# A change to a kernel

A Trainium2 kernel in raw Bass. Each change is traced through the code before it is run; then its result is given, and at the end why.

## The inputs

From the reference program:

~~~python
kernel_name = 'mk_gnn_ffn_d2_gnn_r8_39edf8'
~~~

The reference program's inputs, by name, type and shape:

~~~text
x: float32 [6250, 256]
src: int32 [106250]
dst: int32 [106250]
edge_attr3_1x1: float32 [106250, 1, 1]
L0_gnn_W: float32 [256, 256]
L0_gnn_w_att_src: float32 [1, 4, 64]
L0_gnn_w_att_dst: float32 [1, 4, 64]
L0_ffn_gamma: float32 [256]
L0_ffn_beta: float32 [256]
L0_ffn_Wr: float32 [256, 8]
L0_ffn_br: float32 [8]
L0_ffn_W1: float32 [8, 256, 512]
L0_ffn_b1: float32 [8, 512]
L0_ffn_W2: float32 [8, 512, 256]
L0_ffn_b2: float32 [8, 256]
L1_gnn_W: float32 [256, 256]
L1_gnn_attn_l: float32 [8, 32]
L1_gnn_attn_r: float32 [8, 32]
L1_ffn_Wr: float32 [256, 8]
L1_ffn_br: float32 [8]
L1_ffn_W1: float32 [8, 256, 512]
L1_ffn_b1: float32 [8, 512]
L1_ffn_W2: float32 [8, 512, 256]
L1_ffn_b2: float32 [8, 256]
L1_ffn_gamma: float32 [256]
L1_ffn_beta: float32 [256]
~~~

## The kernel

This version passes the check below. Parts that the changes do not touch are left out, as marked.

~~~python
import concourse.bass as bass
from concourse import mybir
import math
from contextlib import ExitStack, contextmanager
F32 = mybir.dt.float32
BF16 = mybir.dt.bfloat16
F32R = mybir.dt.float32r
I32 = mybir.dt.int32
U32 = mybir.dt.uint32
ALU = mybir.AluOpType
ACT = mybir.ActivationFunctionType
AX = mybir.AxisListType
ENGINE = mybir.EngineType
N = 6250
D = 256
NE = 106250
P = 128
KD = D // P
# ... lines 19 to 22 left out
TB = 125
NB = -(-N // P)
# ... lines 25 to 27 left out
PADN = N + P
NSLOT = 4
AHEAD = 3
G = 104
GT = TILES // G
GTOK = 2 * TB
NG = N // GTOK
E = 8
HID = 512
KH = HID // P
# ... lines 38 to 41 left out
GROUP = 4
# ... lines 43 to 50 left out
ROWS_OF_TILE = 256
SUB = ROWS_OF_TILE // P
NT = (2 * N + E * (ROWS_OF_TILE - 1)) // ROWS_OF_TILE
MOST = -(-N // ROWS_OF_TILE)
REGION = (MOST + 1) * ROWS_OF_TILE
PASSES = ((0, 0), (0, 1), (1, 0))
HEADS = (4, 8)
SBUF_END = 229344
AT_NODES = 24704
AT_W1 = AT_NODES + 20480
AT_W2 = AT_W1 + 4 * E * KD * HID
AT_XP = AT_W2 + 4 * E * KH * D
# ... lines 63 to 81 left out
class Kernel:
# ... lines 83 to 86 left out
    def sem(self, name):
        if name not in self.sems:
            self.sems[name] = self.nc.alloc_semaphore(name=name)
        return self.sems[name]
    def sb(self, name, shape, dt=F32):
        return self.stack.enter_context(self.nc.sbuf_tensor(name, shape, dt))
    def at(self, name, offset, shape, dt=F32):
        return self.nc.alloc_sbuf_tensor_at(name, shape, dt, offset=self.arena + offset)
# ... lines 95 to 102 left out
    def phase(self):
        outer = self.stack
        with ExitStack() as self.stack:
            yield
        self.stack = outer
def emit(nc, a):
# ... lines 109 to 115 stand in the diff
        k.part = k.sb("part", [P, 1])
        k.ones = k.sb("ones", [P, 1])
        k.eps = k.sb("eps", [P, 1])
        k.seg = k.dram("seg_start_penalty", [TILES, P])
        k.segr = k.dram("seg_end_penalty", [TILES, P])
        k.reld = k.dram("rel_rows", [TILES, P], BF16)
# ... lines 122 to 130 left out
        k.yab = k.dram("yab", [1 + 2 * N + ROWS_OF_TILE, D])
# ... lines 132 to 140 left out
        with k.phase():
            k.arena = -(-(SBUF_END - k.nc.sbuf_bytes_remaining) // 32) * 32
            k.srcE = k.sb("srcE1", [P, TILES], I32)
            k.relE = k.sb("relE1", [P, TILES])
            k.n0 = k.sb("n0_1", [1, TILES], I32)
            k.single_row = k.sb("single_row1", [1, TILES])
            k.first_row = k.sb("first_row1", [1, TILES])
            with k.phase():
# ... lines 149 to 154 stand in the diff
                k.zero = k.sb("zero", [P, 1])
                k.blank = k.sb("blank", [P, SUB, D + 1])
                k.expert = k.sb("f0expert", [1, NT], I32)
                k.tile_row = k.sb("f0tile_row", [1, NT], I32)
                k.stage(middle)
# ... lines 160 to 165 left out
def view(words, at, *dims):
    names = "abcde"[:len(dims)]
    part = words[:, at:at + math.prod(dims)]
    return part.rearrange(f"p ({' '.join(names)}) -> p {' '.join(names)}", **dict(zip(names, dims)))
def rows_of(ap, row):
    return ap[bass.ds(row, ROWS), :].rearrange("(b p) d -> p b d", p=TB)
def row_groups(count, size=None):
    size = size or GROUP
    whole, tail = divmod(count, P)
    groups = [(i * P, min(size, whole - i), 0) for i in range(0, whole, size)]
# ... lines 176 to 183 left out
def begin(k):
    nc, a, H = k.nc, k.a, HEADS[0]
    x = a["x"]
    W = D + 2 * H
    S = lambda name: k.sem(f"begin_{name}")
# ... lines 189 to 193 left out
    k.edst = k.dram("edst0", [PADN, 3 * H], BF16)
    with k.phase():
# ... lines 196 to 219 left out
        psT = [k.ps[:, u, 0:KD * P].rearrange("p (h n) -> p h n", h=KD) for u in range(3)]
        psO = [k.ps[:, 3 + u, 0:W] for u in range(3)]
        psW = k.ps[:, 6, 0:512].rearrange("p (h n) -> p h n", h=KD)
        psA = k.ps[:, 7, 0:KD * 2 * H].rearrange("p (h n) -> p h n", h=KD)
        view = lambda ap: ap.rearrange("(g p) e -> p g e", p=G)
        loads = [(dT[:, :, :], view(a["dst_t"])), (prevT[:, :, :], view(a["dst_prev_t"])),
                 (nextT[:, :, :], view(a["dst_next_t"])), (dE[:, :], a["dst_e"]),
# ... lines 227 to 230 left out
        with nc.Block() as block:
            @block.sync
            def _(sp):
# ... lines 234 to 262 left out
                for g in range(NGRP):
# ... lines 264 to 267 left out
                    if g == NGRP - 5:
                        sp.wait_ge(S("step"), PREP)
                        sp.dma_start(view(k.seg), pen[:, :, :]).then_inc(S("kept"), 16)
                        sp.dma_start(view(k.segr), penr[:, :, :]).then_inc(S("kept"), 16)
                        sp.dma_start(view(k.reld), relT[:, :, :]).then_inc(S("kept"), 16)
# ... lines 273 to 286 left out
            def _(dve):
# ... lines 288 to 296 left out
                    dve.sem_inc(S("pause"), 1)
# ... lines 298 to 301 left out
                    dve.sem_inc(S("pause"), 1)
# ... lines 303 to 310 left out
                def rows(g):
                    u = g % XRING
                    dve.wait_ge(S("rstd"), g + 1)
                    dve.sem_inc(S("pause"), 1)
                    for b, n in blocks(g):
                        nc.vector.tensor_scalar(xb[0:n, u, b, :], xb[0:n, u, b, :], mv[0:n, u, b, 0:1], mv[0:n, u, b, 1:2],
                                                ALU.subtract, ALU.mult).then_inc(S("normed"), 1)
# ... lines 318 to 356 left out
            def _(pe):
# ... lines 358 to 368 left out
                def size(m):
# ... lines 370 to 378 left out
                    pe.sem_inc(S("pause"), 1)
# ... lines 380 to 387 left out
                    pe.sem_inc(S("pause"), 1)
# ... lines 389 to 398 left out
            def _(pool):
                nc.gpsimd.memset(k.acc[:, :, :], 0.0).then_inc(S("cleared"), 1)
                pool.wait_ge(S("zpad"), 1)
                pool.dma_start(k.edst[N:PADN, :], zpad[:, :]).then_inc(S("pad"), 16)
                for g, (row, full, tail) in enumerate(groups):
# ... lines 404 to 409 left out
                    pool.sem_inc(S("pause"), 1)
                    nc.gpsimd.tensor_copy(parts[0:n, u, 0:count, 0, :], value).then_inc(S("part0"), 1)
                    pool.wait_ge(S("part0"), g + 1)
                    nc.gpsimd.tensor_tensor(rest[0:n, u, 0:count, 0, :], value, parts[0:n, u, 0:count, 0, :], ALU.subtract).then_inc(S("rest0"), 1)
# ... lines 414 to 416 left out
                    nc.gpsimd.tensor_tensor(rest[0:n, u, 0:count, 1, :], rest[0:n, u, 0:count, 0, :], parts[0:n, u, 0:count, 1, :], ALU.subtract).then_inc(S("rest1"), 1)
# ... lines 418 to 420 left out
                pool.wait_ge(S("cleared"), 1)
            @block.scalar
            def _(act):
# ... lines 424 to 429 left out
                def size(m):
# ... lines 431 to 433 left out
                def turned(m):
# ... lines 435 to 438 left out
                    nc.scalar.copy(xt[:, m % 3, :, 0:n], psT[m % 3][:, :, 0:n]).then_inc(S("xt"), 1)
                def product(m):
# ... lines 441 to 445 left out
                    nc.scalar.copy(tb[0:n, u, b, :], psO[m % 3][0:n, :]).then_inc(S("row"), 1)
# ... lines 447 to 456 left out
def norm_stats(k, dve, tag, x, stats, mv, out, n):
    for b in range(x.shape[1]):
        last = k.nc.vector.bn_stats(stats[:, b, :], x[:, b, :])
    last.then_inc(k.sem(tag + "_stats"), 1)
def norm_var(k, dve, tag, x, stats, mv, out, n):
    dve.wait_ge(k.sem(tag + "_stats"), n)
    dve.sem_inc(k.sem(tag + "_pause"), 1)
    for b in range(x.shape[1]):
        last = k.nc.vector.bn_aggr(mv[:, b, :], stats[:, b, :])
    last.then_inc(k.sem(tag + "_var"), 1)
def norm_root(k, dve, tag, x, stats, mv, out, n):
    dve.wait_ge(k.sem(tag + "_root"), n)
    dve.sem_inc(k.sem(tag + "_pause"), 1)
    k.nc.vector.reciprocal(mv[:, :, 1:2], mv[:, :, 1:2]).then_inc(k.sem(tag + "_rstd"), 1)
def norm_rows(k, dve, tag, x, stats, mv, out, n, each=None, between=None):
    dve.wait_ge(k.sem(tag + "_rstd"), n)
    for b in range(x.shape[1]):
        last = k.nc.vector.tensor_scalar(out[:, b, :], x[:, b, :], mv[:, b, 0:1], mv[:, b, 1:2], ALU.subtract, ALU.mult)
# ... lines 475 to 484 left out
def root_step(k, tag, act, mv, n):
    act.wait_ge(k.sem(tag + "_var"), n)
    k.nc.scalar.activation(mv[:, :, 1:2], mv[:, :, 1:2], ACT.Sqrt, bias=k.eps[0:TB, :]).then_inc(k.sem(tag + "_root"), 1)
def table1(k):
    nc, a, H = k.nc, k.a, HEADS[1]
    W = D + 2 * H
    S = lambda name: k.sem(f"tab_{name}")
# ... lines 492 to 520 left out
    def rows_of_group(ap, g, at=0):
# ... lines 522 to 535 left out
    def first_x(sp):
        sp.wait_ge(k.sem("ex_up"), 2 * NT)
        for g in range(XRING):
            load_x(sp, g)
    def sync(sp):
# ... lines 541 to 553 left out
        sp.wait_ge(k.sem("ex_w1p"), NT)
# ... lines 555 to 570 left out
    def vector(dve):
        nc.vector.memset(zpad[:, :], 0.0).then_inc(S("zpad"), 1)
        def sums(g):
            u = g % XRING
            dve.wait_ge(S(f"x{u}"), 48 * (g // XRING + 1))
            dve.sem_inc(S("pause"), 1)
            for j in range(2):
# ... lines 578 to 580 left out
                last.then_inc(S("half" if j == 0 else "sum"), 1)
                dve.wait_ge(S("half" if j == 0 else "sum"), g + 1)
                dve.sem_inc(S("pause"), 1)
# ... lines 584 to 589 left out
            dve.sem_inc(S("pause"), 1)
# ... lines 591 to 593 left out
        def rows(g):
# ... lines 595 to 600 left out
            dve.sem_inc(S("pause"), 1)
            for b in range(count):
                nc.vector.tensor_scalar(xn[0:n, g % TRING, b, :], xb[0:n, u, b, :], mv[0:n, u, b, 0:1], mv[0:n, u, b, 1:2],
                                        ALU.subtract, ALU.mult).then_inc(S("normed"), 1)
# ... lines 605 to 620 left out
    def tensor(pe):
        pe.wait_ge(S("w"), 32)
        pe.wait_ge(k.sem("ex_evicted"), NT)
# ... lines 624 to 639 left out
            pe.sem_inc(S("pause"), 1)
# ... lines 641 to 649 left out
            pe.sem_inc(S("pause"), 1)
# ... lines 651 to 659 left out
    def gpsimd(pool):
        pool.wait_ge(S("zpad"), 1)
        pool.dma_start(k.edst[N:PADN, :], zpad[:, :]).then_inc(S("pad"), 16)
        for g in range(NGRP):
# ... lines 664 to 668 left out
            pool.sem_inc(S("pause"), 1)
            nc.gpsimd.tensor_copy(parts[0:n, u, 0:count, 0, :], value).then_inc(S("part0"), 1)
            pool.wait_ge(S("part0"), g + 1)
            nc.gpsimd.tensor_tensor(rest[0:n, u, 0:count, 0, :], value, parts[0:n, u, 0:count, 0, :], ALU.subtract).then_inc(S("rest0"), 1)
# ... lines 673 to 675 left out
            nc.gpsimd.tensor_tensor(rest[0:n, u, 0:count, 1, :], rest[0:n, u, 0:count, 0, :], parts[0:n, u, 0:count, 1, :], ALU.subtract).then_inc(S("rest1"), 1)
# ... lines 677 to 679 left out
    def scalar(act):
# ... lines 681 to 684 left out
        def turned(m):
# ... lines 686 to 690 left out
            nc.scalar.copy(xt[:, m % 3, :, 0:n], psT[m % 3][:, :, 0:n]).then_inc(S("xt"), 1)
        def product(m):
            g, b = block_of[m]
            n, u = sizes[g][b], g % TRING
            act.wait_ge(S("product"), m + 1)
            if b == 0 and g >= TRING:
                act.wait_ge(S(f"stored{u}"), 32 * (g // TRING))
            nc.scalar.copy(tb[0:n, u, b, :], psO[m % 3][0:n, :]).then_inc(S("row"), 1)
# ... lines 699 to 705 stand in the diff
            if b == 0 and g + 2 < NGRP:
                root(g + 2)
            turned(m)
            clear(m)
            if m:
# ... lines 711 to 713 left out
def edges(k, layer):
    nc, a, H = k.nc, k.a, HEADS[layer]
# ... lines 716 to 719 left out
    S = lambda name: k.sem(f"edge{layer}_{name}")
    with k.phase():
# ... lines 722 to 749 left out
        ps = k.ps
        psX, psR, psA, psF = ps[0:R, 4, 0:P], ps[:, 5, 0:R], ps[:, 6, 0:R], ps[:, 7, 0:3]
        psCol, psCol2 = ps[0:R, 4, 256:257], ps[0:R, 4, 258:259]
        psFwd, psBack = ps[0:1, 5, P:P + FLAT], ps[0:1, 5, 320:320 + FLAT]
        flat = lambda ap: ap.rearrange("o (h j) -> o h j", h=H)
        hj = lambda ap: ap.rearrange("p (h j) -> p h j", h=H)
        aggr = [ps[:, q, 0:3 * P].rearrange("p (s n) -> p s n", s=3) for q in range(NSLOT)]
        with nc.Block() as block:
            @block.gpsimd
            def _(pool):
                for c in range(CHUNKS):
# ... lines 761 to 764 left out
                    for j in range(CH):
                        row = k.srcE[:, c * CH + j:c * CH + j + 1].bitcast(U32)
                        nc.gpsimd.indirect_dma_start(
                            g[:, u, j, :], None, k.rows, bass.IndirectOffsetOnAxis(ap=row, axis=0),
# ... lines 769 to 772 left out
            def _(sp):
                def load(c, i, u, used=True):
                    _, at0 = nc.values_load_multi_w_load_instructions(
                        k.n0[0:1, bass.ds(c * CH, CH)], engines=[ENGINE.SP], min_val=0, max_val=N - 1,
                        skip_runtime_bounds_check_because="destinations are nodes, clamped at zero on the chip")
# ... lines 778 to 781 left out
                    sem = S(f"loaded{u}")
                    sp.dma_start(relrow[:, u, :].rearrange("p (o n) -> p o n", o=1),
                                 k.reld[bass.ds(rows, CH), :].rearrange("(o t) e -> o (t e)", o=1).rearrange("(z o) n -> z o n", z=1).to_broadcast([P, 1, CH * P])).then_inc(sem, 16)
                    for h in range(H):
                        sp.dma_start(pen[h * CH:(h + 1) * CH, u, :], k.seg[bass.ds(rows, CH), :]).then_inc(sem, 16)
                        sp.dma_start(penr[h * CH:(h + 1) * CH, u, :], k.segr[bass.ds(rows, CH), :]).then_inc(sem, 16)
                    for j in range(CH):
                        sp.dma_start(edw[:, u, j, :], k.edst[bass.ds(at0[j], P), :]).then_inc(sem, 16)
# ... lines 790 to 794 left out
            def act_scores(act, c, i, u):
                n = c + 1
                def first():
                    gathered(act, c, i, u)
                    act.wait_ge(S("zz0"), n)
                    nc.scalar.copy(hj(esrc[:, :]), g[:, u, :, D:W].rearrange("p j h -> p h j")).then_inc(S("esrc"), 1)
                def small():
                    nc.scalar.copy(relc[:, u, :], k.relE[:, bass.ds(c * CH, CH)]).then_inc(S("relc"), 1)
                    nc.scalar.copy(flat(cpen[:, 0:FLAT])[:, :, 1:CH + 1],
                                   k.single_row[0:1, bass.ds(c * CH, CH)].rearrange("o (z j) -> o z j", z=1).to_broadcast([1, H, CH])).then_inc(S("cpen"), 1)
                def expand():
                    act.wait_ge(S("expanded"), n * 4 + 4)
                    act.wait_ge(S("ce"), n * CE - (CE - 1))
                    nc.scalar.copy(hj(ad[:, :]), psA.rearrange("p (j h) -> p h j", h=H)).then_inc(S("ad"), 1)
                def exps():
                    act.wait_ge(S("diff"), n + 1)
                    nc.scalar.activation(wt[:, u, :], dd[:, :], ACT.Exp).then_inc(S("exp"), 1)
                def factor():
# ... lines 813 to 815 left out
                    nc.scalar.activation(frow[:, D:D + H], ce[:, 1, :], ACT.Exp).then_inc(S("frow"), 1)
# ... lines 817 to 821 left out
                    pe.sem_inc(S("pause"), 1)
# ... lines 823 to 856 left out
            def dve_scores(dve, c, i, u):
                n = c + 1
                scan = nc.vector.tensor_tensor_scan
                def one_hot():
                    loaded(dve, i, u)
                    dve.wait_ge(S("expanded"), n * 4)
                    dve.sem_inc(S("pause"), 1)
                    nc.vector.tensor_scalar(pt[:, :], relrow[:, u, :], k.part[:, :], None, ALU.is_equal).then_inc(S("pt"), 1)
# ... lines 865 to 905 left out
                def diff():
# ... lines 907 to 909 left out
                    nc.vector.tensor_tensor(dd[:, :], ll[:, 0, :], ll[:, 1, :], ALU.subtract).then_inc(S("diff"), 1)
# ... lines 911 to 946 left out
            def message_of(dve, c, u, j):
                nc.vector.tensor_tensor(msg[:, j % NSLOT, :].rearrange("p (h d) -> p h d", h=H), g[:, u, j, 0:D].rearrange("p (h d) -> p h d", h=H),
                                        weight(u, j).to_broadcast([P, H, DH]), ALU.mult).then_inc(S("msg_dve"), 1)
# ... lines 950 to 1013 left out
            def _(dve):
                for q in range(NSLOT):
                    nc.vector.memset(ps[:, q, :], 0.0).then_inc(S("added"), 1)
# ... lines 1017 to 1060 left out
def dispatch(k):
    nc, a, H = k.nc, k.a, HEADS[0]
    DH = D // H
    S = lambda name: k.sem(f"n0_{name}")
# ... lines 1065 to 1089 left out
    before = k.sb("n0before", [P, P], BF16)
# ... lines 1091 to 1102 left out
    ps = k.ps
    psX = [ps[:, q, 0:D + H] for q in range(4)]
    psY = [ps[:, 4 + q, 0:KD * P].rearrange("p (h n) -> p h n", h=KD) for q in range(2)]
# ... lines 1106 to 1113 left out
    def sync(sp):
# ... lines 1115 to 1131 left out
        for g in range(NGRP):
# ... lines 1133 to 1137 left out
            if 3 <= g < 3 + E:
                e = g - 3
                sp.dma_start(k.w1[:, e, :, :], a["L0_ffn_W1"][e].rearrange("(h p) n -> p h n", p=P)).then_inc(S("w"), 16)
                sp.dma_start(k.w2[:, e, :, :], a["L0_ffn_W2"][e].rearrange("(c p) n -> p c n", p=P)).then_inc(S("w"), 16)
# ... lines 1142 to 1151 left out
    def tensor(pe):
        def turn_in(g, b):
# ... lines 1154 to 1159 left out
            nc.tensor.transpose(psX[m % 4][0:n, D:D + H], k.acc[0:H, KD, row:row + n], k.ident[0:H, 0:H]).then_inc(S("turned_in"), 1)
# ... lines 1161 to 1165 left out
            pe.sem_inc(S("pause"), 1)
# ... lines 1167 to 1174 left out
            pe.sem_inc(S("pause"), 1)
# ... lines 1176 to 1198 left out
    def scalar(act):
# ... lines 1200 to 1208 left out
        def rows_again(g, b):
            uy, n, m, nb = g % Y0RING, sizes[g][b], first_block[g] + b, len(sizes[g])
            act.wait_ge(S("y"), m + 1)
            if b == 0:
                nc.scalar.copy(y[0:n, uy, 0:nb, :, D], dest[0:n, m:m + nb, :]).then_inc(S("dest"), 1)
            nc.scalar.copy(y[0:n, uy, b, 1, 0:D], y[0:n, uy, b, 0, 0:D]).then_inc(S("y_again"), 1)
# ... lines 1215 to 1223 left out
        def logit(g):
# ... lines 1225 to 1228 left out
            nc.scalar.copy(logits[0:n, g % 2, 0:nb, :], psL[g % 2][0:n, 0:nb, :]).then_inc(S("logit"), 1)
# ... lines 1230 to 1244 left out
            pool.sem_inc(S("pause"), 1)
# ... lines 1246 to 1250 left out
    def vector(dve):
# ... lines 1252 to 1260 left out
            dve.sem_inc(S("pause"), 1)
# ... lines 1262 to 1272 left out
            dve.sem_inc(S("pause"), 1)
# ... lines 1274 to 1276 left out
        def normalise(g, b):
# ... lines 1278 to 1284 left out
            dve.sem_inc(S("pause"), 1)
            nc.vector.tensor_scalar(y[0:n, uy, b, 0, 0:D], xb[0:n, u, b, :], mv[0:n, u, b, 0:1], mv[0:n, u, b, 1:2],
                                    ALU.subtract, ALU.mult).then_inc(S("y"), 1)
        def route_steps(g):
# ... lines 1289 to 1292 left out
            def bias():
                dve.wait_ge(S("logit"), g + 1)
                nc.vector.tensor_tensor(mine, mine, br[0:n, :, :].to_broadcast([n, nb, E]), ALU.add).then_inc(S("biased"), 1)
            def largest():
                dve.wait_ge(S("biased"), g + 1)
                dve.sem_inc(S("pause"), 1)
# ... lines 1299 to 1303 left out
                dve.sem_inc(S("pause"), 1)
# ... lines 1305 to 1313 left out
                dve.sem_inc(S("pause"), 1)
# ... lines 1315 to 1320 left out
            def slots():
                dve.wait_ge(S("counted"), g + 1)
                dve.wait_ge(S("run"), g + 1)
                nc.vector.tensor_tensor(slot[0:n, 0:nb, :], psC[u][0:n, 0:nb, :], k.run[0:n, :, :].to_broadcast([n, nb, E]), ALU.add).then_inc(S("slot"), 1)
            def pick():
                dve.wait_ge(S("slot"), g + 1)
                dve.sem_inc(S("pause"), 1)
# ... lines 1328 to 1333 left out
                dve.sem_inc(S("pause"), 1)
# ... lines 1335 to 1342 left out
        nc.vector.memset(k.zero[:, :], 0.0).then_inc(S("made"), 1)
# ... lines 1344 to 1348 left out
        for s in range(SUB):
            nc.vector.tensor_scalar(k.blank[:, s, D:D + 1], k.part[:, :], float(1 + 2 * N + s * P), None, ALU.add).then_inc(S("made"), 1)
        nc.vector.tensor_scalar(before[:, :], k.iota[:, :], k.part[:, :], None, ALU.is_gt).then_inc(S("made"), 1)
        nc.vector.tensor_scalar(dest[:, :, 1], k.iota[:, 0:NB], float(P), k.part[:, :], ALU.mult, ALU.add).then_inc(S("dest_made"), 1)
# ... lines 1353 to 1356 left out
        dve.wait_ge(S("made"), 8 + SUB)
# ... lines 1358 to 1377 left out
def nodes1(k):
    nc, H = k.nc, HEADS[1]
    DH = D // H
    S = lambda name: k.sem(f"n1_{name}")
# ... lines 1382 to 1387 left out
    size = lambda m: sizes[block_of[m][0]][block_of[m][1]]
# ... lines 1389 to 1395 left out
    with k.phase():
# ... lines 1397 to 1403 left out
        ps = k.ps
        psX = [ps[:, q, 0:D + H] for q in range(4)]
        psY = [ps[:, 4 + q, 0:KD * P].rearrange("p (h n) -> p h n", h=KD) for q in range(3)]
# ... lines 1407 to 1413 left out
        with nc.Block() as block:
# ... lines 1415 to 1433 left out
            def _(pe):
                def turn_in(m):
# ... lines 1436 to 1440 left out
                    nc.tensor.transpose(psX[m % 4][0:n, D:D + H], k.acc[0:H, KD, m * P:m * P + n], k.ident[0:H, 0:H]).then_inc(S("turned_in"), 1)
# ... lines 1442 to 1446 left out
                    pe.sem_inc(S("pause"), 1)
# ... lines 1448 to 1458 left out
            def _(act):
                def exps(m):
# ... lines 1461 to 1466 left out
                    nc.scalar.activation(ex[0:n, q, :], ex[0:n, q, :], ACT.Exp, scale=-1.0).then_inc(S("exp"), 1)
# ... lines 1468 to 1471 left out
                def place(m):
                    n = size(m)
                    act.wait_ge(S("turned_back"), m + 1)
                    nc.scalar.copy(k.acc[:, 0:KD, m * P:m * P + n], psY[m % 3][:, :, 0:n]).then_inc(S("yt"), 1)
# ... lines 1476 to 1504 left out
            def _(dve):
# ... lines 1506 to 1527 left out
                    dve.sem_inc(S("pause"), 1)
# ... lines 1529 to 1531 left out
                def normalise(g):
# ... lines 1533 to 1540 left out
                    dve.sem_inc(S("pause"), 1)
                    for b in range(nb):
                        nc.vector.tensor_scalar(y[0:n, g % 2, b, :], xb[0:n, u, b, :], mv[0:n, u, b, 0:1], mv[0:n, u, b, 1:2],
                                                ALU.subtract, ALU.mult).then_inc(S("y"), 1)
# ... lines 1545 to 1558 left out
def middle(k):
# ... lines 1560 to 1564 left out
    with k.nc.Block() as block:
        @block.sync
        def _(sp):
# ... lines 1568 to 1572 left out
            sp.wait_ge(k.sem("rt_tables"), 1)
            tile_sync(sp, 0, EARLY)
            table_early(sp)
            tile_sync(sp, EARLY, NT)
# ... lines 1577 to 1601 left out
def route(k):
    nc, a = k.nc, k.a
    S = lambda name: k.sem(f"rt_{name}")
    ones8 = k.sb("rt_ones8", [1, E])
    gap = k.sb("rt_gap", [P, NB, 1])
    e2 = k.sb("rt_e2", [P, NB, 1])
    den = k.sb("rt_den", [P, NB, 1])
# ... lines 1609 to 1612 left out
    begun = k.at("rt_begun", AT_XP + 12 * NT * E, [1, E, MOST])
# ... lines 1614 to 1617 left out
    past = k.at("rt_past", AT_XP, [1, NT, E - 1])
    expertf = k.sb("rt_expertf", [1, NT, 1])
    own = k.at("rt_own", AT_XP + 4 * NT * E, [1, NT, E])
    part = k.at("rt_part", AT_XP + 8 * NT * E, [1, NT, E])
    local = k.sb("rt_local", [1, NT, 1])
    limit = k.sb("rt_limit", [1, NT, 1])
    def sync(sp):
        sp.wait_ge(S("end"), 1)
        _, ends = nc.values_load_multi_w_load_instructions(
            end[0:1, 0:E], engines=[ENGINE.SP], min_val=0, max_val=E * REGION - ROWS_OF_TILE,
            skip_runtime_bounds_check_because="a region has a tile more than its expert can fill")
        for e in range(E):
            sp.dma_start(k.xs[bass.ds(ends[e], ROWS_OF_TILE), :].rearrange("(s p) d -> p s d", p=P),
                         k.blank[:, :, :]).then_inc(S("blanks"), 16)
# ... lines 1632 to 1639 stand in the diff
            chain[0] += 1
            ins.then_inc(S("step"), 1)
            dve.wait_ge(S("step"), chain[0])
        dve.wait_ge(k.sem("n0_run"), k.routed)
        nc.vector.tensor_copy(end[:, :], k.run[0:1, 0, :]).then_inc(S("end"), 1)
        nc.vector.memset(ones8[:, :], 1.0)
        nc.vector.tensor_tensor(gap[:, :, :], k.best[:, :, 1:2], k.best[:, :, 0:1], ALU.subtract).then_inc(S("gap"), 1)
        nc.vector.tensor_scalar(start[:, :], k.iota[0:1, 0:MOST], float(ROWS_OF_TILE), None, ALU.mult)
        link(nc.vector.tensor_scalar(region[:, :], k.iota[0:1, 0:E], float(REGION), None, ALU.mult))
        link(nc.vector.tensor_tensor(count[:, :, 0], k.run[0:1, 0, :], region[:, :], ALU.subtract))
        link(nc.vector.tensor_tensor(begun[:, :, :], start[:, :].rearrange("p (z j) -> p z j", z=1).to_broadcast([1, E, MOST]),
                                     count[:, :, :].to_broadcast([1, E, MOST]), ALU.is_lt))
        link(nc.vector.tensor_reduce(tiles[:, :], begun[:, :, :], AX.X, ALU.add))
        link(nc.vector.tensor_tensor_scan(tiles_upto[:, :], ones8[:, :], tiles[:, :], 0.0, ALU.mult, ALU.add))
        link(nc.vector.tensor_tensor(tiles_before[:, 0, :], tiles_upto[:, :], tiles[:, :], ALU.subtract))
        link(nc.vector.tensor_scalar(last_tile[:, 0, :], tiles[:, :], -1.0, 0.0, ALU.add, ALU.max))
        link(nc.vector.tensor_tensor(past[:, :, :], tiles_upto[0:1, 0:E - 1].rearrange("o (z e) -> o z e", z=1).to_broadcast([1, NT, E - 1]),
                                     k.iota[0:1, 0:NT].rearrange("o (t z) -> o t z", z=1).to_broadcast([1, NT, E - 1]), ALU.is_le))
        link(nc.vector.tensor_reduce(expertf[:, :, 0], past[:, :, :], AX.X, ALU.add))
        link(nc.vector.tensor_copy(k.expert[:, :], expertf[:, :, 0]))
        each = k.iota[0:1, 0:E].rearrange("o (z e) -> o z e", z=1).to_broadcast([1, NT, E])
        link(nc.vector.tensor_tensor(own[:, :, :], each, expertf[:, :, :].to_broadcast([1, NT, E]), ALU.is_equal))
        for value, into in ((tiles_before, local), (last_tile, limit)):
            link(nc.vector.tensor_tensor(part[:, :, :], own[:, :, :], value[0:1, :, :].to_broadcast([1, NT, E]), ALU.mult))
            link(nc.vector.tensor_reduce(into[:, :, 0], part[:, :, :], AX.X, ALU.add))
        link(nc.vector.tensor_tensor(local[:, :, 0], k.iota[0:1, 0:NT], local[:, :, 0], ALU.subtract))
        link(nc.vector.tensor_tensor(local[:, :, 0], local[:, :, 0], limit[:, :, 0], ALU.min))
        link(nc.vector.tensor_scalar(local[:, :, 0], local[:, :, 0], float(ROWS_OF_TILE), None, ALU.mult))
        link(nc.vector.scalar_tensor_tensor(local[:, :, 0], expertf[:, :, 0], float(REGION), local[:, :, 0], ALU.mult, ALU.add))
        link(nc.vector.tensor_copy(k.tile_row[:, :], local[:, :, 0]))
        dve.sem_inc(S("tables"), 1)
        dve.wait_ge(S("e2"), 1)
# ... lines 1672 to 1685 stand in the diff
    dest = k.sb("ex_dest", [P, 4, SUB], I32)
# ... lines 1687 to 1699 stand in the diff
        return which
    def expert_of(engine, t):
        return values_of(engine, k.expert, t, E - 1, "a count of seven comparisons")
    def early(sp):
        sp.dma_start(b1[:, :, :], a["L0_ffn_b1"].rearrange("e p c -> p e c")).then_inc(S("b1"), 16)
# ... lines 1705 to 1707 left out
    def sync(sp, first, last):
        for t in range(first, last):
            if t % 4 == 0:
                at = values_of(ENGINE.SP, k.tile_row, t, E * REGION - ROWS_OF_TILE, "a tile of an expert's region")
# ... lines 1712 to 1714 left out
            sp.dma_start(xs[:, t % 2, :, :], k.xs[bass.ds(at[t % 4], ROWS_OF_TILE), :].rearrange("(s p) d -> p s d", p=P)).then_inc(S(f"xs{t % 2}"), 16)
            if t == 1:
                sp.wait_ge(k.sem("n0_turned_in"), NB)
                for e in range(E):
                    sp.dma_start(b2[:, e, :], a["L0_ffn_b2"][e:e + 1, :].to_broadcast([P, D])).then_inc(S("b2"), 16)
    def gpsimd(pool):
        def spread(t):
            pool.wait_ge(S("evicted"), t + 1)
            if t:
                pool.wait_ge(S(f"stored{(t - 1) % 2}"), 16 * SUB * ((t - 1) // 2 + 1))
            pool.sem_inc(S("pause"), 1)
            for s in range(SUB):
                nc.gpsimd.indirect_dma_start(
                    k.yab, bass.IndirectOffsetOnAxis(ap=dest[:, t % 4, s:s + 1].bitcast(U32), axis=0),
                    out[:, t % 2, s, :], None).then_inc(S(f"stored{t % 2}"), 16)
        pool.wait_ge(S("b1"), 16)
        pool.wait_ge(k.sem("rt_tables"), 1)
        pool.wait_ge(k.sem("n0_w"), 32 * E)
        for t in range(NT):
            q = t % 2
# ... lines 1735 to 1741 stand in the diff
            pool.sem_inc(S("pause"), 1)
            mine = k.w1[:, bass.ds(which[t % 4], 1), :, :].rearrange("p o h n -> p (o h) n")
            nc.gpsimd.tensor_tensor(w1p[:, q, 1, :, :], mine, w1p[:, q, 0, :, :], ALU.subtract).then_inc(S("w1p"), 1)
            if t >= 2:
                spread(t - 2)
        for t in range(NT - 2, NT):
            spread(t)
    def landed(sp):
        for q in range(2):
            sp.wait_ge(S(f"stored{q}"), 16 * SUB * (NT // 2))
    def tensor(pe):
        def turn(t):
            q = t % 2
            pe.wait_ge(S(f"xs{q}"), 16 * (t // 2 + 1))
            pe.sem_inc(S("pause"), 1)
            for s in range(SUB):
# ... lines 1758 to 1760 left out
        def up(t):
# ... lines 1762 to 1764 left out
            for c in range(KH):
                for h in range(KD):
                    for m, (v, w) in enumerate(PASSES):
                        last = nc.tensor.matmul(psH[q][c], w1p[:, q, v, h, c * P:(c + 1) * P], xp[:, q, w, h, :],
                                                start=(h == 0 and m == 0), stop=(h == KD - 1 and m == 2))
                if c % 2:
# ... lines 1771 to 1783 stand in the diff
        turn(0)
        turn(1)
        up(0)
        for t in range(NT):
            if t % 4 == 0:
                which = expert_of(ENGINE.PE, t)
            if t + 2 < NT:
                turn(t + 2)
            if t + 1 < NT:
                up(t + 1)
            down(t, which[t % 4])
    def scalar(act):
        def high(t, e):
            q = t % 2
            nc.scalar.copy(w1p[:, q, 0, :, :], k.w1[:, bass.ds(e, 1), :, :].rearrange("p o h n -> p (o h) n")).then_inc(S("w1_high"), 1)
        def gelu(t):
            q = t % 2
            if t >= 2:
                act.wait_ge(S("down"), t - 1)
            act.wait_ge(S("b1s"), t + 1)
            for c in range(KH):
# ... lines 1805 to 1819 stand in the diff
        for t in range(NT):
            gelu(t)
            if t + 2 < NT:
# ... lines 1823 to 1829 stand in the diff
            q = t % 2
            dve.wait_ge(S("turned"), t + 1)
            if t >= 4:
                dve.wait_ge(S(f"stored{q}"), 16 * SUB * (t // 2 - 1))
            dve.sem_inc(S("pause"), 1)
            nc.vector.tensor_copy(dest[:, t % 4, :], xs[:, q, :, D]).then_inc(S("dest"), 1)
            if t >= 2:
                dve.wait_ge(S("up"), 2 * t - 2)
                dve.sem_inc(S("pause"), 1)
# ... lines 1839 to 1842 left out
            dve.sem_inc(S("pause"), 1)
            nc.vector.tensor_copy(xp[:, q, 0, :, :], xT[:, q, :, :]).then_inc(S("x_high"), 1)
            dve.wait_ge(S("x_high"), t + 1)
            dve.sem_inc(S("pause"), 1)
            nc.vector.tensor_tensor(xp[:, q, 1, :, :], xT[:, q, :, :], xp[:, q, 0, :, :], ALU.subtract).then_inc(S("xp"), 1)
        def evict(t, e):
            q = t % 2
            dve.wait_ge(S("down"), t + 1)
# ... lines 1851 to 1863 stand in the diff
    return sync, tensor, scalar, gpsimd, vector, early, landed
def ffn1(k):
    nc, a = k.nc, k.a
    S = lambda name: k.sem(f"f1_{name}")
    K = 2
    w1 = k.sb("f1w1", [P, K, KD, HID])
    w2 = k.sb("f1w2", [P, K, KH, D])
    w2s = w2
    b1 = k.sb("f1b1", [P, K, KH])
    b2 = k.sb("f1b2", [1, K, D])
# ... lines 1874 to 1892 left out
    hT = k.sb("f1hT", [P, 2, K, KH, GTOK])
    w1p = k.sb("f1w1p", [P, 2, K, KD, HID], F32R)
    w2p = k.sb("f1w2p", [P, 2, K, KH, D], F32R)
    xp = k.sb("f1xp", [P, 2, 2, KD, GTOK], F32R)
    hp = k.sb("f1hp", [P, 2, 2, K, KH, GTOK], F32R)
    ps = k.ps
    psH = [[ps[:, 2 * q + c // 2, (c % 2) * 256:(c % 2) * 256 + GTOK] for c in range(KH)] for q in range(2)]
    psY = [ps[0:TB, 4 + q, 0:2 * D].rearrange("p (t d) -> p t d", t=2) for q in range(2)]
    with nc.Block() as block:
        @block.sync
        def _(sp):
            for dst, src in [(gamma[:, 0, :], a["L1_ffn_gamma"].to_broadcast([TB, D])), (beta[:, 0, :], a["L1_ffn_beta"].to_broadcast([TB, D])),
# ... lines 1905 to 1910 left out
            for j in range(K):
                sp.dma_start(w1[:, j, :, :], a["L1_ffn_W1"][bass.ds(which[j], 1), :, :].rearrange("o (h p) n -> p (o h) n", p=P)).then_inc(S("w"), 16)
                sp.dma_start(w2[:, j, :, :], a["L1_ffn_W2"][bass.ds(which[j], 1), :, :].rearrange("o (c p) n -> p (o c) n", p=P)).then_inc(S("w"), 16)
                sp.dma_start(b1[:, j, :], a["L1_ffn_b1"][bass.ds(which[j], 1), :, :].rearrange("o p c -> p (o c)")).then_inc(S("w"), 16)
                sp.dma_start(b2[:, j, :], a["L1_ffn_b2"][bass.ds(which[j], 1), :]).then_inc(S("w"), 16)
        @block.tensor
        def _(pe):
            for h in range(KD):
                last = nc.tensor.matmul(ps[:, 0, h:h + 1], k.ysum[:, h * P:(h + 1) * P], k.ones[:, :], start=True, stop=True)
# ... lines 1920 to 1922 left out
            for h in range(KD):
                last = nc.tensor.matmul(ps[0:1, 1, 0:E], mean[:, h:h + 1], wr[:, h, :], start=(h == 0), stop=(h == KD - 1))
            last.then_inc(S("logit_ps"), 1)
            pe.wait_ge(S("pair"), 1)
            nc.tensor.matmul(ps[:, 2, 0:K], ones[:, :], pair[:, 0:K], start=True, stop=True).then_inc(S("pcol_ps"), 1)
            pe.wait_ge(S("b2m"), 1)
            for j in range(K):
                last = nc.tensor.matmul(ps[0:TB, 3, 0:D], ones[:, 0:TB], b2m[:, j, :], start=(j == 0), stop=(j == K - 1))
            last.then_inc(S("bias_ps"), 1)
        @block.gpsimd
        def _(pool):
# ... lines 1934 to 1936 left out
            nc.gpsimd.tensor_tensor(w1p[:, 1, :, :, :], w1[:, :, :, :], w1p[:, 0, :, :, :], ALU.subtract).then_inc(S("w1p"), 1)
            pool.wait_ge(S("w1p"), 2)
        @block.scalar
        def _(act):
            act.wait_ge(S("mean_ps"), 1)
            nc.scalar.mul(mean[:, :], ps[:, 0, 0:KD], 1.0 / N).then_inc(S("mean"), 1)
            for n in range(2):
                act.wait_ge(S("shifted"), n + 1)
                nc.scalar.activation(row[:, 2, :], row[:, 1, :], ACT.Exp).then_inc(S("ex"), 1)
            act.wait_ge(S("gap"), 1)
            nc.scalar.activation(pair[:, 3:4], pair[:, 2:3], ACT.Exp).then_inc(S("ex"), 1)
        @block.vector
        def _(dve):
# ... lines 1950 to 1957 left out
            def softmax(n):
                link(nc.vector.tensor_reduce(row[:, 4, 0:1], row[:, 0, :], AX.X, ALU.max))
                nc.vector.tensor_scalar(row[:, 1, :], row[:, 0, :], row[:, 4, 0:1], None, ALU.subtract).then_inc(S("shifted"), 1)
# ... lines 1961 to 1972 left out
            nc.vector.tensor_tensor(pair[:, 2:3], best[:, 1:2], best[:, 0:1], ALU.subtract).then_inc(S("gap"), 1)
# ... lines 1974 to 1983 left out
            nc.vector.tensor_scalar(b2m[:, 1, :], b2[:, 1, :], pcol[0:1, 1:2], None, ALU.mult).then_inc(S("b2m"), 1)
# ... lines 1985 to 1989 left out
    with nc.Block() as block:
# ... lines 1991 to 2012 left out
        def _(pe):
            pe.sem_inc(S("down"), 2)
            pe.sem_inc(S("up"), 2 * K)
            def up(g, q):
                pe.wait_ge(S("xp"), g + 1)
                for j in range(K):
                    pe.wait_ge(S("gelu"), g * K + (j + 1))
# ... lines 2020 to 2025 left out
            def down(g, q):
                pe.wait_ge(S("hp"), g * K + K)
# ... lines 2028 to 2034 left out
                last.then_inc(S("down"), 1)
# ... lines 2036 to 2042 left out
        def _(act):
            act.sem_inc(S("gelu"), 2)
            def gelu(g, q):
                act.wait_ge(S("down"), g + 1)
                for j in range(K):
# ... lines 2048 to 2050 left out
                    last.then_inc(S("gelu"), 1)
                    act.wait_ge(S("gelu"), g * K + (j + 3))
                    act.sem_inc(S("pause"), 1)
                    nc.scalar.copy(hp[:, q, 0, j, :, :], hT[:, q, j, :, :]).then_inc(S("h_high"), 1)
# ... lines 2055 to 2061 left out
        def _(dve):
            dve.sem_inc(S("read"), 2)
# ... lines 2064 to 2066 left out
            def finish(g, i, q):
# ... lines 2068 to 2072 left out
                dve.wait_ge(S("down"), n + 2)
                nc.vector.tensor_tensor(yg[:, q, :, :], psY[q], yg[:, q, :, :], ALU.add).then_inc(S("read"), 1)
# ... lines 2075 to 2082 left out
            def split_x(g, q):
                dve.wait_ge(S("up"), g * K + K)
                dve.sem_inc(S("pause"), 1)
# ... lines 2086 to 2088 left out
                dve.sem_inc(S("pause"), 1)
                nc.vector.tensor_tensor(xp[:, q, 1, :, :], mine, xp[:, q, 0, :, :], ALU.subtract).then_inc(S("xp"), 1)
            def split_h(g, q):
                for j in range(K):
                    dve.wait_ge(S("h_high"), g * K + (j + 1))
                    dve.sem_inc(S("pause"), 1)
                    nc.vector.tensor_tensor(hp[:, q, 1, j, :, :], hT[:, q, j, :, :], hp[:, q, 0, j, :, :], ALU.subtract).then_inc(S("hp"), 1)
# ... lines 2096 to 2132 left out
        H = HEADS[layer]
# ... lines 2134 to 2159 left out
~~~

## The check

Each version is built for the chip and then run in the instruction-level simulator with its race detector on. The run must end, and the outputs must be finite and agree with the reference within bounds. A version can fail by a data race, a semaphore race, a deadlock, NaN or inf, wrong values, a read of memory that it has not written, or a refusal by the build. The simulator fills memory that was never written with NaN and refuses most reads of bytes that still belong to an earlier tile.

## Change 1, to the kernel above

~~~diff
--- before.py
+++ after.py
@@ -109,7 +109,9 @@
     k = Kernel(nc, a)
     with k.root:
         k.ps = k.root.enter_context(nc.psum_tensor("ps", [P, 8, 512], F32))
-        k.acc = k.sb("acc", [P, 3, PADN])
+        k.acc_at = -(-(SBUF_END - k.nc.sbuf_bytes_remaining) // 32) * 32
+        k.sb("acc_arena", [P, 3 * PADN + 8])
+        k.acc = k.nc.alloc_sbuf_tensor_at("acc", [P, 3, PADN], F32, offset=k.acc_at)
         k.ident = k.sb("ident", [P, P])
         k.iota = k.sb("iota", [P, P])
         k.iota_b = k.sb("iota_b", [P, P], BF16)
@@ -149,6 +151,7 @@
                 k.sb("arena", [P, (AT_END - 4 * 5 * TILES) // 4])
                 k.w1 = k.at("f0w1", AT_W1, [P, E, KD, HID])
                 k.w2 = k.at("f0w2", AT_W2, [P, E, KH, D])
+                k.w2p = k.nc.alloc_sbuf_tensor_at("f0w2p", [P, E, KH, 2, D], F32R, offset=k.acc_at)
                 k.share = k.sb("share", [P, NB, 2])
                 k.best = k.sb("best", [P, NB, 2])
                 k.run = k.sb("run", [P, 1, E])
@@ -699,7 +702,9 @@
         def clear(m):
             cols = slice(m * CLEAR, min(PADN, (m + 1) * CLEAR))
             if cols.start < PADN:
-                nc.scalar.copy(k.acc[0:H, KD, cols], k.zero[0:H, :].to_broadcast([H, cols.stop - cols.start])).then_inc(S("cleared"), 1)
+                size = cols.stop - cols.start
+                nc.scalar.copy(k.acc[:, 0:KD, cols], k.zero[:, :].rearrange("p (h n) -> p h n", h=1).to_broadcast([P, KD, size])).then_inc(S("cleared"), 1)
+                nc.scalar.copy(k.acc[0:H, KD, cols], k.zero[0:H, :].to_broadcast([H, size])).then_inc(S("cleared"), 1)
         root(0)
         root(1)
         for m, (g, b) in enumerate(block_of):
@@ -1632,8 +1637,13 @@
     def landed(sp):
         sp.wait_ge(S("blanks"), 16 * E)
     def scalar(act):
-        act.wait_ge(S("gap"), 1)
-        nc.scalar.activation(e2[:, :, :], gap[:, :, :], ACT.Exp).then_inc(S("e2"), 1)
+        act.wait_ge(k.sem("n0_w"), 32 * E)
+        act.wait_ge(k.sem("n0_turned_in"), NB)
+        for e in range(E):
+            nc.scalar.copy(k.w2p[:, e, :, 0, :], k.w2[:, e, :, :]).then_inc(S("w2_high"), 1)
+            if e == 0:
+                act.wait_ge(S("gap"), 1)
+                nc.scalar.activation(e2[:, :, :], gap[:, :, :], ACT.Exp).then_inc(S("e2"), 1)
     def vector(dve):
         chain = [0]
         def link(ins):
@@ -1672,14 +1682,16 @@
         link(nc.vector.tensor_scalar(den[:, :, :], e2[:, :, :], 1.0, None, ALU.add))
         link(nc.vector.reciprocal(k.share[:, :, 0:1], den[:, :, :]))
         link(nc.vector.tensor_tensor(k.share[:, :, 1:2], k.share[:, :, 0:1], e2[:, :, :], ALU.mult))
+        for e in range(E):
+            dve.wait_ge(S("w2_high"), e + 1)
+            dve.sem_inc(S("pause"), 1)
+            nc.vector.tensor_tensor(k.w2p[:, e, :, 1, :], k.w2[:, e, :, :], k.w2p[:, e, :, 0, :], ALU.subtract).then_inc(S("w2_low"), 1)
     return sync, scalar, vector, landed
 def experts(k):
     nc, a = k.nc, k.a
     S = lambda name: k.sem(f"ex_{name}")
-    spare = k.acc[:, KD, :]
-    PIECE = -(-PADN // NT)
     b1 = k.sb("ex_b1", [P, E, KH])
-    b2 = view(spare, 0, E, D)
+    b2 = view(k.acc[:, KD, :], 2 * E * KH * D - KD * PADN, E, D)
     gamma = k.sb("ex_gamma", [P, KD])
     beta = k.sb("ex_beta", [P, KD])
     xs = k.sb("ex_xs", [P, 2, SUB, D + 1])
@@ -1687,13 +1699,14 @@
     w1p = k.at("ex_w1p", AT_NODES, [P, 2, 2, KD, HID], F32R)
     b1s = k.sb("ex_b1s", [P, 2, KH])
     xT = k.at("ex_xT", AT_NODES + 16 * KD * HID, [P, 2, KD, ROWS_OF_TILE])
-    hT = view(spare, E * D + 2 * SUB * D, 2, KH, ROWS_OF_TILE)
+    hT = k.at("ex_hT", AT_W2, [P, 2, KH, ROWS_OF_TILE])
+    hp = k.at("ex_hp", AT_W2 + 8 * KH * ROWS_OF_TILE, [P, 2, 2, KH, ROWS_OF_TILE], F32R)
     xp = k.at("ex_xp", AT_XP, [P, 2, 2, KD, ROWS_OF_TILE], F32R)
-    out = view(spare, E * D, 2, SUB, D)
+    out = k.at("ex_out", AT_W2 + 24 * KH * ROWS_OF_TILE, [P, 2, SUB, D])
     ps = k.ps
     psX = [ps[:, q, 0:KD * ROWS_OF_TILE].rearrange("p (h n) -> p h n", h=KD) for q in range(2)]
     psH = [[ps[:, 2 + 2 * q + c // 2, (c % 2) * ROWS_OF_TILE:(c % 2 + 1) * ROWS_OF_TILE] for c in range(KH)] for q in range(2)]
-    psY = [ps[:, 6 + q, 0:SUB * D].rearrange("p (s d) -> p s d", s=SUB) for q in range(2)]
+    psY = ps[:, 6:6 + SUB, :]
     def values_of(engine, table, t, most, why):
         _, which = nc.values_load_multi_w_load_instructions(
             table[0:1, t:t + 4], engines=[engine], min_val=0, max_val=most, skip_runtime_bounds_check_because=why)
@@ -1735,7 +1748,7 @@
             if t % 4 == 0:
                 which = expert_of(ENGINE.Pool, t)
             if t >= 2:
-                pool.wait_ge(S("gelu"), t - 1)
+                pool.wait_ge(S("gelu"), 2 * t - 2)
                 pool.sem_inc(S("pause"), 1)
             nc.gpsimd.tensor_copy(b1s[:, q, :], b1[:, bass.ds(which[t % 4], 1), :].rearrange("p o c -> p (o c)")).then_inc(S("b1s"), 1)
             pool.wait_ge(S("w1_high"), t + 1)
@@ -1771,13 +1784,15 @@
                     last.then_inc(S("up"), 1)
         def down(t, e):
             q = t % 2
-            pe.wait_ge(S("gelu"), t + 1)
-            if t >= 2:
-                pe.wait_ge(S("evicted"), t - 1)
+            pe.wait_ge(S("hp"), 2 * t + 2)
+            if t:
+                pe.wait_ge(S("evicted"), t)
             for s in range(SUB):
                 for c in range(KH):
-                    last = nc.tensor.matmul(psY[q][:, s, :], hT[:, q, c, s * P:(s + 1) * P],
-                                            k.w2[:, bass.ds(e, 1), c, :].rearrange("p o n -> p (o n)"), start=(c == 0), stop=(c == KH - 1))
+                    nc.tensor.matmul(psY[:, s, :], hp[:, q, 0, c, s * P:(s + 1) * P],
+                                     k.w2p[:, bass.ds(e, 1), c, :, :].rearrange("p o v d -> p (o v d)"), start=(c == 0), stop=False)
+                    last = nc.tensor.matmul(psY[:, s, 0:D], hp[:, q, 1, c, s * P:(s + 1) * P],
+                                            k.w2p[:, bass.ds(e, 1), c, 0, :].rearrange("p o d -> p (o d)"), start=False, stop=(c == KH - 1))
             last.then_inc(S("down"), 1)
         pe.wait_ge(k.sem("rt_tables"), 1)
         pe.wait_ge(k.sem("n0_w"), 32 * E)
@@ -1805,15 +1820,17 @@
                 if c % 2 == 0:
                     act.wait_ge(S("up"), 2 * t + 1 + c // 2)
                 last = nc.scalar.activation(hT[:, q, c, :], psH[q][c], ACT.Gelu, bias=b1s[:, q, c:c + 1])
-            last.then_inc(S("gelu"), 1)
-        def clear(t):
-            cols = slice(t * PIECE, min(PADN, (t + 1) * PIECE))
-            nc.scalar.copy(k.acc[:, 0:KD, cols], k.zero[:, :].rearrange("p (h n) -> p h n", h=1).to_broadcast([P, KD, cols.stop - cols.start])).then_inc(S("cleared"), 1)
+                if c % 2:
+                    last.then_inc(S("gelu"), 1)
+                    act.wait_ge(S("gelu"), 2 * t + 1 + c // 2)
+                    act.sem_inc(S("pause"), 1)
+                    nc.scalar.copy(hp[:, q, 0, c - 1:c + 1, :], hT[:, q, c - 1:c + 1, :]).then_inc(S("h_high"), 1)
         act.wait_ge(k.sem("rt_tables"), 1)
         act.wait_ge(k.sem("n0_w"), 32 * E)
         act.wait_ge(k.sem("n0_turned_in"), NB)
         act.wait_ge(k.sem("n0_y"), NB)
         k.rows_kept(act)
+        act.wait_ge(k.sem("rt_w2_low"), E)
         which = expert_of(ENGINE.Activation, 0)
         high(0, which[0])
         high(1, which[1])
@@ -1823,7 +1840,6 @@
                 if (t + 2) % 4 == 0:
                     which = expert_of(ENGINE.Activation, t + 2)
                 high(t + 2, which[(t + 2) % 4])
-            clear(t)
     def vector(dve):
         dve.wait_ge(S("norm"), 32)
         def scale(t):
@@ -1851,13 +1867,26 @@
             if t >= 2:
                 dve.wait_ge(S(f"stored{q}"), 16 * SUB * (t // 2))
             dve.sem_inc(S("pause"), 1)
-            nc.vector.tensor_tensor(out[:, q, :, :], psY[q], b2[:, bass.ds(e, 1), :].to_broadcast([P, SUB, D]), ALU.add).then_inc(S("evicted"), 1)
+            nc.vector.tensor_tensor(out[:, q, :, :], psY[:, :, 0:D], b2[:, bass.ds(e, 1), :].to_broadcast([P, SUB, D]), ALU.add).then_inc(S("half"), 1)
+            dve.wait_ge(S("half"), t + 1)
+            dve.sem_inc(S("pause"), 1)
+            nc.vector.tensor_tensor(out[:, q, :, :], psY[:, :, D:2 * D], out[:, q, :, :], ALU.add).then_inc(S("evicted"), 1)
+        def split_h(t):
+            q = t % 2
+            if t >= 2:
+                dve.wait_ge(S("down"), t - 1)
+            for n in range(2):
+                dve.wait_ge(S("h_high"), 2 * t + n + 1)
+                dve.sem_inc(S("pause"), 1)
+                part = slice(2 * n, 2 * n + 2)
+                nc.vector.tensor_tensor(hp[:, q, 1, part, :], hT[:, q, part, :], hp[:, q, 0, part, :], ALU.subtract).then_inc(S("hp"), 1)
         scale(0)
         scale(1)
         dve.wait_ge(S("b2"), 16 * E)
         for t in range(NT):
             if t % 4 == 0:
                 which = expert_of(ENGINE.DVE, t)
+            split_h(t)
             if t + 2 < NT:
                 scale(t + 2)
             evict(t, which[t % 4])
~~~

### Trace

1. The diff, hunk by hunk.
- `emit`: `k.acc` becomes an alias at `k.acc_at` over a reserved `acc_arena` of 3*PADN+8 words.
- Layer-0 phase: `k.w2p`, F32R [P, E, KH, 2, D], at `k.acc_at`.
- `table1` scalar `clear`: now also clears `k.acc[:, 0:KD, cols]`, with a second increment of `tab_cleared`.
- `route` scalar: eight copies w2 to w2p high, with e2 after the first. `route` vector: eight subtractions for the low half.
- `experts`: b2 moves within acc, hT/hp/out move to AT_W2, psY becomes banks 6 and 7 whole, Pool's gelu count doubles, `down` uses hp and w2p, gelu is split in halves, `clear` goes, `evict` is in two steps, `split_h` is new.

2. Sizes. PADN = 6250+128 = 6378. acc is 3*6378 = 19134 words, the arena 19142. w2p takes 8*4*2*256 = 16384 words from word 0. b2 sits in `k.acc[:, KD, :]` at 2*8*4*256 - 2*6378 = 16384-12756 = 3628, so at acc word 16384, exactly where w2p ends. It takes 2048 words, to 18432, inside 19134; in the slice 3628+2048 = 5676, below 6378. The rounding of `acc_at` costs at most 31 bytes and the arena has 32 spare. If the allocator itself pads to 32, 19142*4 = 76568 is padded to 76576. The space closes.

3. AT_W2 area. k.w2 is 4*8*4*256 = 32768 bytes. hT: 2*4*256*4 = 8192 bytes, and 8*KH*ROWS = 8192 agrees. hp: 2*2*4*256*4 = 16384 bytes, ending at 24576 = 24*4*256. out: 2*2*256*4 = 4096 bytes, ending at 28672, below 32768. No overlap between them.

4. Who still reads k.w2 when hT is written? ScalarE's high copies are earlier on its own queue, and DVE's low subtractions read w2 too. ScalarE waits `act.wait_ge(k.sem("rt_w2_low"), E)` before `high`, hence before gelu(0). Each low waits `w2_high` e+1, so all high copies are complete as well. hp high is ScalarE, behind the same wait; hp low is DVE after `h_high`; out is DVE after `down`. All are ordered.

5. Who still reads acc when w2p is written? The node phase transposes `k.acc[...]` in `turn_in`; the ScalarE wait `n0_turned_in >= NB` precedes route's first copy into w2p. NB = 49. Does `turned_in` rise once per block? The printed increment is on the last transpose, the H-row one; matmuls complete in program order by the Trainium skill (TensorE), so this covers the KD transposes of that block. The other earlier acc users are the memset in `begin` and the edge phase, in earlier Blocks; the y transposes read y and write PSUM. Layer 0 does not put yt back into acc in printed lines; y goes to DRAM rows. b2's DMA already waits `n0_turned_in`. Does the DVE low write depend on the same wait? It waits `w2_high`, transitively so.

6. Deadlock in route. The table chain on DVE runs before it waits e2, and waits only `n0_run`. ScalarE now waits n0_w and turned_in before e2; those come from node-phase work on SP and PE, which sit ahead in their queues. Could node-phase DVE work be behind? `route.vector` follows node DVE work in `middle`, and route waits nothing of experts. ScalarE needs `gap` after copy 0; gap is issued by DVE before e2. No cycle. SP's `ends` wait needs only `end`.

7. Reads of expert 0's table and the w2p in `down`. PE waits `hp >= 2t+2`; hp's DVE writes follow the DVE w2 low work on its own queue, and hp low waits h_high, which follows ScalarE's wait on rt_w2_low. So PE(hp) sees w2p complete through both halves. Does DVE see its own `w2_low`? The count on ScalarE reached E, fine.

8. `down` operands. Moving operand `p o v d` is 2*256 = 512 columns of F32R; 512 fp32 is one bank, psY[:, s, :] is bank 6+s. lhsT is hp[..., 128], K=128. The second matmul writes columns 0:256 in the same bank. Flags: start at c=0 sets the 512 columns, then 256 columns accumulate; next c accumulates; stop=False for the last 512-wide one at c=3, then stop=True on the 256-wide one. No matmul with stop=True writes columns 256:512. The Trainium skill (PSUM) says last_mm has no observable effect on hardware. Result: hh*wh + hl*wh in 0:D, hh*wl in D:2D. Sum is three passes, correct. Both operands are F32R tensors, as w1p and xp are, and are written by ScalarE copy and DVE subtract. Does `(o v d)` merge? v stride 256, d stride 1: contiguous. In `(o d)` o is size 1.

9. psY reuse. One pair of banks for all t. PE waits `evicted >= t` before down(t), raised by evict(t-1)'s second read; the first read is waited by `half`. DVE's read of bank 6 and 7 follows `down >= t+1`, and PE's next write follows evicted. Banks 6 and 7 elsewhere: table1 use of psW and psA, banks 6 and 7? table1 PE waits `ex_evicted >= NT`, covering. Other users in node phase: psY bank 4-5 and unprinted psL/psC in 6,7, read by ScalarE and DVE for the router; those DVE reads precede on its queue and the `n0_run` chain. down(0) follows hp, which follows DVE's own order and ScalarE's copies, after `logit` and `slot`. Closed.

10. Order cycle in the main loop. DVE at t: split_h(t), scale(t+2), evict(t). split_h(t) needs h_high to 2t+2, from gelu(t), which needs up to 2t+2 and `down >= t-1`. up(t) is issued at PE trip t-1 before down(t-1). down(t-1) needs hp 2t, from split_h(t-1): done. PE trip t: turn(t+2), up(t+1), down(t). up(t+1) needs xp from scale(t+1), at DVE trip t-1. turn(t+2) needs xs(t+2) and perhaps psX freed by scale(t). down(t) needs evict(t-1), DVE trip t-1, which needs down(t-1). scale(t+2) needs turned(t+3): turn(t+2), before up(t+1) and down(t) in PE order; its `up >= 2(t+2)-2 = 2t+2` is up(t), done. up(t+1) overwriting psH[q] of t-1 needs gelu(t-1); lines 1762 to 1764, which may hold a wait for it, are left out.

11. Such a wait would matter: `gelu` now rises twice per tile. Lines left out at 1762-1764 are unchanged, and `up(t)` starts `q = ...`, with a wait for xp and probably one more. If it were `gelu >= t-1`, doubled counts would make it weak: up(4) would pass at gelu 3, i.e. half of gelu(1), while needing gelu(2). Three lines hold q, an xp wait, and either a w1p wait or a conditional. But another order may cover psH: up(t) needs w1p(t). Pool's w1p(t) has w1_high(t) first, which ScalarE issues after gelu(t-2): `high(t+2)` follows gelu(t) on the strict FIFO queue. So w1p >= t+1 implies w1_high(t) completed, hence gelu(t-2) done, and Pool also waits `gelu >= 2t-2` itself before b1s and w1p: all of gelu(t-2). That orders psH[q] for up(t) provided w1p is waited, which any correct version needs. Closed without the hidden line.

12. hT and hp reuse. gelu(t) writes hT[q] while split_h(t-2) read it: ScalarE waits `down >= t-1`, i.e. down(t-2), which needed hp 2t-2, so split_h(t-2) finished. hp high[q] was read by down(t-2): same wait. DVE hp low waits `down >= t-1` too. Pool b1s: gelu >= 2t-2 covers tile t-2. Gelu's own copy waits `gelu >= 2t+1+c//2`: t=0, c=1 gives 1, c=3 gives 2; right. h_high: 2t+n+1 right.

13. out reuse. evict(t) waits stored{q} 32*(t//2), as before; spread(t) is after evicted t+1, the final sum. Its `pool.wait_ge` deadlock: Pool at t needs gelu 2t-2, then spread(t-2) needs evicted t-1; evict(t-2) needs down(t-2), no Pool work of t+1. ScalarE high(t+2) has no Pool wait besides older w1p reuse, covered by b1s? high(t+2) overwrites w1p[q] high read by up(t) and Pool(t); gelu(t) waits up 2t+2, and up needed w1p. Covered.

14. Clearing. table1 `clear(m)` covers cols of CLEAR for m over the blocks, so KD rows get the same columns as row KD. acc regions are b2 and w2p: ScalarE's clear must follow down(NT-1) and evict. Does table1 scalar wait on it? `turned(m)` comes before clear(m) and waits on PE, and PE waits `ex_evicted >= NT`; evicted NT follows all downs and all b2 reads. The view `p (h n)` h=1 broadcast to [P,KD,size] is the removed form, legal.

15. `tab_cleared` consumers. It now rises twice per trip. Is there a wait on it, in lines 701-713 or elsewhere? Lines 711-713 are left out after `if m:`, holding product calls and perhaps a final wait such as `cleared >= count`. A final wait at half count would leave the last clears of the queue only by Block end; not a printed failure. In edges the accumulators are read after the Block's end barrier.

16. Race detector on acc rows: old clear of the first rows was in experts, and nothing between needs them zero; layer-1 edges follow table1. `begin`'s cleared sem has another prefix. The removed `ex_cleared` may be awaited somewhere: the printed middle and table1 lines name `ex_evicted`, `ex_up`, `ex_w1p`; none prints ex_cleared.

17. Weighing: the riskiest new access is w2p over acc at route's first copy, closed by `n0_turned_in >= NB`; next the doubled gelu count, closed by w1p following `w1_high`. The residual risk is hidden waits on `cleared` or `gelu`. Forecast: passes.

Verdict before the run: it passes the check (chance of passing: 73 in 100).

### Result

The version read memory that it had not written, or went out of bounds.

~~~text
RuntimeError: Attempt to read data for sbuf tensor acc_49 (id: 7) accessed memory that's potentially conflicting with
  - f0w2p_35877 (line 154, 
~~~

## Trying a fix

The message, cut after "line 154,", refuses a read through acc_49 of bytes that f0w2p wrote. `k.w2p` fills 16384 words on all 128 partitions. Rows 0 and 1 of `k.acc` hold 2*6378 = 12756, so 3628 words reach row `KD`. The new `clear` in `table1` rewrites rows `0:KD` on `P` partitions, but row `KD` only on `0:H`, eight partitions. The other 120 still hold w2p words there. The refused read is likely layer 1's accumulation in `edges`: its `aggr` view spans all partitions and three rows, though its reading line is left out. The old `spare` views belonged to acc itself; placing `k.w2p` there set off the fault. A repair can rewrite those partitions through acc after the last `down`; `clear` already stands there.

~~~diff
--- before.py
+++ after.py
@@ -704,6 +704,5 @@
             if cols.start < PADN:
                 size = cols.stop - cols.start
-                nc.scalar.copy(k.acc[:, 0:KD, cols], k.zero[:, :].rearrange("p (h n) -> p h n", h=1).to_broadcast([P, KD, size])).then_inc(S("cleared"), 1)
-                nc.scalar.copy(k.acc[0:H, KD, cols], k.zero[0:H, :].to_broadcast([H, size])).then_inc(S("cleared"), 1)
+                nc.scalar.copy(k.acc[:, :, cols], k.zero[:, :].rearrange("p (h n) -> p h n", h=1).to_broadcast([P, KD + 1, size])).then_inc(S("cleared"), 1)
         root(0)
         root(1)
~~~

One copy now writes all three rows on all partitions, so no w2p word remains in the cleared columns. `clear` follows `turned`, which likely waits for a transpose issued behind `ex_evicted >= NT`, so w2p and b2 are no longer read. `tab_cleared` again rises once per call, as in the passing kernel. No space is added. The remaining risks are `CLEAR` not covering every column, a different refused reader, or a fault that this one hid. Chance of passing: 80 in 100.

The patched version passed the check.

The run confirms that clearing row `KD` on all partitions cures the refusal; the patched version was not run on a chip. It does not show which access was refused: the layer-1 reader and the wait inside `turned` were guesses at left-out lines. The patch adds no wait and keeps `k.w2p`, the split of `hT` and the moved clear. The return to one `tab_cleared` increment per call was not tested alone.

## Why change 1 failed

Once another tensor has written a byte, this check wants the byte rewritten under the old name before most reads of it by the old name. The rule comes from the message and the check's text.

Before the change, the `spare` views `b2`, `hT` and `out` wrote these lanes under acc's own name, so clearing eight partitions was enough.

The printed reads of the accumulated values in row KD take only `k.acc[0:H, KD, ...]`, and VectorE lanes are independent by the Trainium skill (VectorE), so the stale lanes should not reach an output on a chip (not run). By the printed lines, then, the patch only quiets the check: the added lanes that it clears hold values that no output uses.

The trace in hindsight. Step 14 went wrong. It wrote that the "KD rows get the same columns as row KD" and compared columns only. The partition range `k.acc[0:H, KD, cols]` was not set against the shape of `k.w2p`, which covers all partitions. Step 2 had the number needed: w2p ends at word 16384, past 12756 where row KD begins.

Of acc's bytes, step 16 considered only whether they are zero in time for layer 1. It did not ask what the layer-1 code touches on partitions 8 to 127, though `aggr` with shape [P, 3, P] was printed. Nor did it note that the new alias, unlike the old spare views, writes under another name.

Step 15 saw the doubled `S("cleared")` increments and left them open. The patched version has one per call; the message does not bear on that count. Of the accesses to acc's bytes, step 17 ranked only the first write of `k.w2p` as risky, not the return of the bytes to acc. It was wrong to leave only hidden waits as the residual risk, and its forecast of a pass was false.

To carry over. When a new named tensor is laid over an existing one, check that every byte which the new one writes and the old name later reads, in a read of the kind that this check refuses (most are), is first rewritten under the old name, on each partition and column of that read, even in lanes whose values are never used.
